# A change to a kernel

A Trainium2 kernel in raw Bass. Each change is traced through the code before it is run; then its result is given, and at the end why.

## The inputs

From the reference program:

~~~python
kernel_name = 'mk_adj_ffn_d1_adj_r2_a705f4'
~~~

The reference program's inputs, by name, type and shape:

~~~text
x: float32 [8, 1024, 128]
adj: int32 [8, 1024, 1024]
L0_gnn_weight: float32 [3, 128, 128]
L0_gnn_w_ih: float32 [384, 128]
L0_gnn_w_hh: float32 [384, 128]
L0_gnn_b_ih: float32 [384]
L0_gnn_b_hh: float32 [384]
L0_ffn_Wg: float32 [128, 8]
L0_ffn_bg: float32 [8]
L0_ffn_W1: float32 [8, 128, 256]
L0_ffn_b1: float32 [8, 256]
L0_ffn_W2: float32 [8, 256, 128]
L0_ffn_b2: float32 [8, 128]
~~~

## The kernel

This version passes the check below. Parts that the changes do not touch are left out, as marked.

~~~python
import concourse.bass as bass
from concourse import mybir
from contextlib import ExitStack
F32 = mybir.dt.float32
R32 = mybir.dt.float32r
I32 = mybir.dt.int32
U32 = mybir.dt.uint32
BF16 = mybir.dt.bfloat16
ALU = mybir.AluOpType
ACT = mybir.ActivationFunctionType
AX = mybir.AxisListType.X
ENGINE = mybir.EngineType
P = 128
B = 8
N = 1024
T = N // P
LAYERS = 3
CH = 512
CT = CH // P
EPS = 1e-5
STG = 4
E = 8
# ... lines 23 to 37 stand in the diff
def need(eng, sem, value):
    if value > 0:
        eng.wait_ge(sem, value)
# ... lines 41 to 76 left out
class Memory:
    def __init__(self, nc):
        self.nc = nc
        self.top = (nc.sbuf_base + 31) // 32 * 32
        self.where = {}
    def new(self, name, shape, dt=F32):
        size = 2 if dt == BF16 else 4
# ... lines 84 to 87 left out
        return self.nc.alloc_sbuf_tensor_at(name, shape, dt, offset=self.where[name])
    def over(self, name, shape, dt, below, at=0):
        self.where[name] = self.where[below] + at
        return self.nc.alloc_sbuf_tensor_at(name, shape, dt, offset=self.where[name])
def gnn_ffn(nc, x, adj, weight, w_ih, w_hh, b_ih, b_hh, Wg, bg, W1, b1, W2, b2, out):
    with ExitStack() as whole:
        def sem(name):
            return whole.enter_context(nc.semaphore(name))
        psum = whole.enter_context(nc.psum_tensor("banks", [P, 8, CH], F32))
        mem = Memory(nc)
        sb = mem.new
        sorted_x = [nc.dram_tensor(f"sorted_x{r}", (RS, P), F32, kind="Internal").ap() for r in range(ROUNDS)]
        sorted_y = [nc.dram_tensor(f"sorted_y{r}", (TILES[r] * CH, P), F32, kind="Internal").ap() for r in range(ROUNDS)]
# ... lines 101 to 109 stand in the diff
        slots = sb("slots", [P, B * T * TOP], I32)
        y_rows = sb("y_rows", [P, B * T * TOP], I32)
        zeros = sb("zeros", [P, 1, P])
        b1_all = sb("b1_all", [P, E * HC])
        stage = sb("stage", [P, STG, N], I32)
        A = [sb(f"A{i}", [P, T, N], R32) for i in range(2)]
        hT = [sb(f"hT{i}", [P, 2, CH]) for i in range(2)]
        hT_hi = [sb(f"hT_hi{i}", [P, 2, CH], R32) for i in range(2)]
        hT_lo = [sb(f"hT_lo{i}", [P, 2, CH], R32) for i in range(2)]
        hN_hi = [sb(f"hN_hi{i}", [P, T, P], R32) for i in range(2)]
        hN_lo = [sb(f"hN_lo{i}", [P, T, P], R32) for i in range(2)]
        ag_hi = [sb(f"ag_hi{i}", [P, CH], R32) for i in range(2)]
        ag_lo = [sb(f"ag_lo{i}", [P, CH], R32) for i in range(2)]
        rt = [sb(f"rt{i}", [P, CH]) for i in range(2)]
# ... lines 124 to 138 left out
        xrT = sb("xrT", [P, 2, CH])
# ... lines 140 to 149 left out
        beats = sb("beats", [P, T, E, E], BF16)
        ties = sb("ties", [P, T, E, E], BF16)
        before = sb("before", [P, E, E], BF16)
# ... lines 153 to 156 left out
        rank = mem.over("rank", [P, T, E], F32, "pos")
        region = sb("region", [P, T, E])
        keep_count = sb("keep_count", [P, B])
        high_row = sb("high_row", [P, T])
# ... lines 161 to 172 stand in the diff
        edges = sb("edges", [P, E])
        tile_no_i = mem.over("tile_no_i", [P, MOST], I32, "xr0")
        full_i = mem.over("full_i", [P, KT], I32, "xr0", 256)
# ... lines 176 to 226 stand in the diff
        wT = zt[1][:, 0:384].rearrange("p (i e) -> p i e", i=3)
        wihT = zh[0][:, 0:384]
        brow = zh[1][0:6, 0:P]
        bg_row = rt[0][0:1, 384:384 + E]
# ... lines 231 to 251 left out
        ag_full = sem("ag_full")
# ... lines 253 to 256 left out
        hn_full = sem("hn_full")
        in_full = sem("in_full")
        r_done = sem("r_done")
        z_done = sem("z_done")
# ... lines 261 to 265 left out
        h_done = sem("h_done")
# ... lines 267 to 281 left out
        padded = sem("padded")
        w1_in = sem("w1_in")
# ... lines 284 to 289 stand in the diff
        y_rows_made = sem("y_rows_made")
        xg_in = [sem(f"xg_in{i}") for i in range(3)]
        xt_full = sem("xt_full")
        x_hi = sem("x_hi")
        x_lo = sem("x_lo")
# ... lines 295 to 304 stand in the diff
        sum_step = sem("sum_step")
        summed = sem("summed")
        out_stored = [sem(f"out_stored{i}") for i in range(2)]
        late_hi = sem("late_hi")
        late_lo = sem("late_lo")
        id_bf = sem("id_bf")
# ... lines 311 to 316 left out
        d_gelu = sem("d_gelu")
        d_masked = [sem(f"d_masked{c}") for c in range(HC)]
# ... lines 319 to 325 left out
        passed_by = {e: sem(f"passed_{e}") for e in ("sp", "pool", "act", "dve", "pe")}
        def of(table, m):
            return table[0:1, m:m + 1]
        def hidden(l, what):
            return what[0] if l == 0 else what[1]
        def x2_tile(b, t, n=1):
            v = x2[:, T * b + t:T * b + t + n, :]
            return v.rearrange("p o d -> p (o d)") if n == 1 else v
        STRETCH = [(0, FIRST_TILE[1]), (FIRST_TILE[1], M)]
        LATE = {s: LAST - 1 + s for s in range(2)}
        def steps(s):
# ... lines 337 to 352 stand in the diff
        block = whole.enter_context(nc.Block())
        @block.sync
        def _(sp):
            av = adj.rearrange("b (t p) n -> b t p n", p=P)
            def rows(b, t):
                need(sp, a_made, 8 * b + t - STG + 1)
                sp.dma_start(stage[:, t % STG, :], av[b, t, :, :]).then_inc(stage_in[t % STG], 16)
            def pads(r):
                sp.wait_ge(tab_done, r + 1)
# ... lines 362 to 369 stand in the diff
                    r = round_at(m)
# ... lines 371 to 390 stand in the diff
            for t in range(T):
                rows(0, t)
            for b in range(LAST - 1):
                for t in range(T):
                    rows(b + 1, t)
                if b == 0:
# ... lines 397 to 408 stand in the diff
            for n in steps(0):
                for r in PADS_AT:
# ... lines 411 to 415 left out
                if n == -2:
                    sp.wait_ge(prep_lo, LAST + 1)
# ... lines 418 to 427 stand in the diff
                step(1, n)
                if n == STRETCH[1][0]:
                    sp.dma_start(b2_raw[:, :], b2).then_inc(b2_raw_in, 16)
# ... lines 431 to 437 stand in the diff
                sp.dma_start(out.rearrange("b (t p) d -> b p t d", p=P)[LAST, :, CT * c:CT * c + CT, :],
                             x2_tile(LAST, CT * c, CT)).then_inc(late_stored, 16)
            for p in range(2):
                sp.wait_ge(out_stored[p], 16 * ((LAST + 1 - p) // 2))
            sp.wait_ge(late_stored, 32)
        @block.gpsimd
        def _(pool):
            nc.gpsimd.memset(mhalf[:, :], -0.5).then_inc(id_made, 1)
            nc.gpsimd.memset(ident[:, :], 0.0).then_inc(id_made, 1)
# ... lines 447 to 495 left out
            def gather(q, first, end):
                r = round_of(q)
                if q == FIRST_GRAPH[r] and first == 0:
                    pool.wait_ge(y_rows_made, r + 1)
                    for k in range(2):
                        pool.wait_ge(y_stored[k], 16 * ((FIRST_TILE[r + 1] + 1 - k) // 2))
                    pool.sem_inc(passed_by["pool"], 1)
                if q == 0 and first == 0:
                    pool.wait_ge(a_made, 8 * B)
                need(pool, summed, 2 * (q - 1))
                pool.sem_inc(passed_by["pool"], 1)
                for t in range(first, end):
                    for j in range(TOP):
                        at = W * q + TOP * t + j
# ... lines 510 to 515 stand in the diff
                        keep(b, l, c)
                        if l == 2 and c == 0:
# ... lines 518 to 529 left out
            nc.gpsimd.iota(full_i[:, :], pattern=[[CH, KT]], base=0, channel_multiplier=0).then_inc(tables_made, 1)
            nc.gpsimd.iota(edges_i[:, :], pattern=[[REG, E]], base=0, channel_multiplier=0).then_inc(tables_made, 1)
# ... lines 532 to 537 left out
            for q in range(3):
                gather(q, 0, T)
# ... lines 540 to 547 stand in the diff
            act.dma_start(w_raw, weight.rearrange("i d e -> d i e")).then_inc(w_loaded, 16)
# ... lines 549 to 590 left out
            def graph(b):
                more = b < LAST
                for l in range(LAYERS):
                    for c in range(2):
                        n = chunk_no(b, l, c)
                        act.wait_ge(ag_full, n + 1)
                        need(act, in_full, n - 1)
                        nc.scalar.activation(ag_hi[c][:, :], AG[c], ACT.Copy).then_inc(ag_his, 1)
# ... lines 599 to 601 left out
                    for c in range(2):
                        n = chunk_no(b, l, c)
                        act.wait_ge(r_full, n + 1)
                        need(act, h_done, n - 1)
# ... lines 606 to 612 stand in the diff
                        if l == 2 and more:
                            input_turned(b + 1, c)
                        if l == 2 and c == 1 and b in HEAD:
                            step(HEAD[b], STRETCH[HEAD[b]][0] - 2)
# ... lines 617 to 619 left out
                        nc.scalar.activation(rt[c][:, :], rt[c][:, :], ACT.Tanh, bias=bcol[:, 2:3]).then_inc(n_done, 1)
# ... lines 621 to 628 left out
            def step(s, n):
                m = n + 2
# ... lines 631 to 653 stand in the diff
                for c in range(2):
                    if i == AT[s]["result"][c]:
                        turned(LATE[s], c, TRF)
                        if s == 1:
                            act.wait_ge(tr_free, turn("result", LAST, c) + 1)
                            nc.scalar.activation(xd_hi[:, c, :], xrT[:, c, :], ACT.Copy).then_inc(late_hi, 1)
                if s == 1 and i == AT[s]["scores"] + 1:
                    act.wait_ge(h_done, 6 * B)
                    nc.scalar.activation(ident_bf[:, :], ident[:, :], ACT.Copy).then_inc(id_bf, 1)
            def unit(u):
                k = u % 2
                c2, e = UNITS[u]
                for c in range(HC):
# ... lines 667 to 673 stand in the diff
                    nc.scalar.activation(g_hi[k][c], gm[k][c], ACT.Copy).then_inc(d_hi[c], 1)
            def turn_back(c2):
                act.wait_ge(d_down, E * c2 + E)
                nc.scalar.activation(yT[c2][:, :], YT[c2], ACT.Copy).then_inc(yT_made, 1)
# ... lines 678 to 698 left out
        def _(dve):
# ... lines 700 to 715 left out
            def convert(b, t):
                dve.wait_ge(stage_in[t % STG], 16 * (2 * b + t // STG + 1))
                if t == 0:
                    need(dve, ag_full, 6 * (b - 1))
                nc.vector.tensor_scalar(A[b % 2 if b < LAST else 0][:, t, :], stage[:, t % STG, :], 0, None,
                                        ALU.not_equal).then_inc(a_made, 1)
# ... lines 722 to 743 left out
            def break_ties(b):
                m = 7 * b
                lower = before[:, :, :].rearrange("p (o i) j -> p o (i j)", o=1).to_broadcast([P, T, E * E])
# ... lines 747 to 762 left out
            def places(b, tr):
                m = 8 * b
                at = turn("count", b)
# ... lines 766 to 793 left out
            def then(ins):
                tabs[0] += 1
                ins.then_inc(tab, 1)
                dve.wait_ge(tab, tabs[0])
            def first_tiles(r):
                z = scratch[r]
                count = counts[:, FIRST_GRAPH[r + 1] - 1, :]
                then(nc.vector.tensor_tensor(z.over[:, :, :], count.rearrange("p (e o) -> p e o", o=1).to_broadcast([P, E, KT]),
                                             full[:, :].rearrange("p (o k) -> p o k", o=1).to_broadcast([P, E, KT]), ALU.is_gt))
                then(nc.vector.tensor_reduce(z.tiles_of[:, :], z.over[:, :, :], AX, ALU.add))
                mine = z.tiles_of[:, :].rearrange("p (o j) -> p o j", o=1).to_broadcast([P, E, E])
# ... lines 805 to 824 stand in the diff
                then(nc.vector.tensor_tensor(tab_pad[:, E * r:E * r + E], count, edges[:, :], ALU.add))
                dve.sem_inc(tab_done, 1)
            def result_rows(r):
                at = slice(W * FIRST_GRAPH[r], W * FIRST_GRAPH[r + 1])
# ... lines 829 to 833 left out
                nc.vector.tensor_copy(row_in[:, 0:n], slots[:, at]).then_inc(row_step, 1)
# ... lines 835 to 845 left out
            def node_major_lo(b, l, c):
                dve.wait_ge(tok_hi, 4 * b + 2 * l + c + 1)
                nc.vector.tensor_tensor(hN_lo[1][:, CT * c:CT * c + CT, :], TR[c].rearrange("p (t d) -> p t d", t=CT),
                                        f32(hN_hi[1][:, CT * c:CT * c + CT, :]), ALU.subtract).then_inc(tr_free, 1)
# ... lines 850 to 853 left out
            def split_first():
                dve.wait_ge(w1_in, 16)
                dve.wait_ge(ag_full, 6 * (LAST - 1))
# ... lines 857 to 867 stand in the diff
                for h in range(2):
                    t = slice(CT * h, CT * h + CT)
                    nc.vector.tensor_tensor(got[:, p, t, 0, :], got[:, p, t, 0, :], got[:, p, t, 1, :], ALU.add).then_inc(sum_step, 1)
                for h in range(2):
                    t = slice(CT * h, CT * h + CT)
                    dve.wait_ge(sum_step, 2 * q + h + 1)
                    nc.vector.tensor_tensor(x2_tile(q, CT * h, CT), x2_tile(q, CT * h, CT), got[:, p, t, 0, :], ALU.add).then_inc(summed, 1)
            def totals(kind, at):
                for q in sorted(SUMS_AT):
                    if SUMS_AT[q] == (kind, at):
                        total(q)
            def graph(b):
                more = b < LAST
                for l in range(LAYERS):
# ... lines 882 to 885 left out
                    for c in range(2):
                        n = chunk_no(b, l, c)
                        dve.wait_ge(ag_his, n + 1)
                        nc.vector.tensor_tensor(ag_lo[c][:, :], AG[c], f32(ag_hi[c][:, :]), ALU.subtract).then_inc(ag_los, 1)
                    if l == 0 and 1 <= b < LAST:
                        for c in range(2):
# ... lines 892 to 899 stand in the diff
                        dve.wait_ge(hn_full, n + 1)
                        nc.vector.scalar_tensor_tensor(out=rt[c][:, :], in0=HN, scalar=bcol[:, 5:6],
                                                       in1=rt[c][:, :], op0=ALU.add, op1=ALU.mult).then_inc(t_done, 1)
                        dve.wait_ge(t_done, n + 1)
                        dve.wait_ge(in_full, n + 1)
                        nc.vector.tensor_tensor(rt[c][:, :], IN, rt[c][:, :], ALU.add).then_inc(t2_done, 1)
                        if b == LAST:
                            dve.wait_ge(z_done, n + 1)
# ... lines 908 to 951 left out
            expert = {}
            def step(s, n):
                first, end = STRETCH[s]
                late = LATE[s]
                i = n - first
# ... lines 957 to 986 stand in the diff
                    if i == AT[s]["last"][c]:
                        residual(late, c, TRF)
# ... lines 989 to 997 left out
                if s == 1 and i == AT[s]["result"][1] + 1:
                    dve.wait_ge(late_hi, 2)
                    for c in range(2):
                        nc.vector.tensor_tensor(xd_lo[:, c, :], xrT[:, c, :], f32(xd_hi[:, c, :]), ALU.subtract).then_inc(late_lo, 1)
# ... lines 1002 to 1007 left out
                if n == RESULT_ROWS_AT[0]:
                    result_rows(0)
                if s == 0:
# ... lines 1011 to 1023 stand in the diff
                nc.vector.tensor_copy(b2_hi[:, :], b2_raw[:, :]).then_inc(b2_step, 1)
                dve.wait_ge(b2_step, 1)
                nc.vector.tensor_tensor(b2_lo[:, :], b2_raw[:, :], f32(b2_hi[:, :]), ALU.subtract).then_inc(b2_step, 1)
            def unit(u):
                k = u % 2
                for c in range(HC):
# ... lines 1030 to 1036 stand in the diff
            def late_total(c2):
                dve.wait_ge(yB_full, c2 + 1)
                nc.vector.tensor_tensor(x2_tile(LAST, CT * c2, CT), YB[c2].rearrange("p (t d) -> p t d", t=CT),
                                        x2_tile(LAST, CT * c2, CT), ALU.add).then_inc(late_summed, 1)
# ... lines 1041 to 1063 left out
            for l in range(LAYERS):
                src = fused[l][:, 0:384].rearrange("p (i e) -> p i e", i=3)
                ins = nc.vector.tensor_tensor(wi_lo[:, l, :, :], src, f32(wi_hi[:, l, :, :]), ALU.subtract)
# ... lines 1067 to 1081 left out
            for n in body(1):
                step(1, n)
                if n == STRETCH[1][1] - 2:
                    small_bias()
            for u in range(len(UNITS)):
# ... lines 1087 to 1095 stand in the diff
                at = turn(kind, b, c)
                need(pe, tr_free, at if alone else at - 1)
                for t in range(CT):
                    ins = nc.tensor.transpose(tr[:, P * t:P * t + P], src(t), ident[:, :])
                ins.then_inc(tr_full, 1)
            def output_turn(kind, b, l, c, tr, alone=False):
                pe.wait_ge(h_done, chunk_no(b, l, c) + 1)
# ... lines 1103 to 1109 left out
            def scores(b, tr, alone=False):
                at = turn("scores", b)
# ... lines 1112 to 1116 left out
            def count(b, tr, alone=False):
                at = turn("count", b)
# ... lines 1119 to 1207 left out
            def step(s, n):
                i = n - STRETCH[s][0]
                late = LATE[s]
# ... lines 1211 to 1220 stand in the diff
                    p = m % 2
                    pe.wait_ge(w1_set, m + 1)
# ... lines 1223 to 1233 stand in the diff
                    pe.wait_ge(prep_lo, B)
                    pe.wait_ge(a_made, 8 * LAST + CT)
                    pe.wait_ge(x_lo, STRETCH[0][1])
                    aggregate(LAST, 0, 0, 0)
                    pe.wait_ge(g_made, 2 * STRETCH[0][1] - 1)
# ... lines 1239 to 1260 stand in the diff
                for c in range(2):
                    if i == AT[s]["last"][c]:
                        output_turn("last", late, 2, c, TRF, True)
# ... lines 1264 to 1273 left out
            def unit_up(u):
# ... lines 1275 to 1283 left out
                for c in range(HC):
                    need(pe, d_gelu, HC * u + c - 1)
                    at = HC * e + c
                    hi, lo = w1_all[:, e, P * c:P * c + P], w1_all[:, e, HC * P + P * c:HC * P + P * c + P]
# ... lines 1288 to 1290 left out
            def unit_down(u):
                k = u % 2
# ... lines 1293 to 1299 stand in the diff
            def turn_back(c2):
                pe.wait_ge(yT_made, c2 + 1)
                for t in range(CT):
# ... lines 1303 to 1329 left out
            pe.wait_ge(x_lo, M)
# ... lines 1331 to 1333 left out
                sel_rows(c2)
            for c in range(HC):
# ... lines 1336 to 1341 stand in the diff
                nc.tensor.matmul(YT[c2], b2_lo[:, :], selT[:, c2, :], start=False, stop=False)
            for u in range(len(UNITS) + 1):
                if u < len(UNITS):
# ... lines 1345 to 1367 left out
~~~

## The check

Each version is built for the chip and then run in the instruction-level simulator with its race detector on. The run must end, and the outputs must be finite and agree with the reference within bounds. A version can fail by a data race, a semaphore race, a deadlock, NaN or inf, wrong values, a read of memory that it has not written, or a refusal by the build. The simulator fills memory that was never written with NaN and refuses most reads of bytes that still belong to an earlier tile. The race detector takes semaphore waits and drains, with what follows from them, as order. Queue order serves between TensorE's matmuls and transposes, except in the row-tile case below; on another engine it does not order a compute instruction's write after an earlier compute instruction's read, whatever the distance. It also counts as data races, when nothing orders them, two engines on one PSUM bank and 32-partition quadrant, reads included; two matmuls from different row tiles of one tiling mode into one bank and quadrant; and two Pool instructions in which different Q7 cores both read or both write the same 16 partitions, the cores being counted from each operand's start partition. A wait on an engine's compute instruction covers its earlier compute instructions. Most reads of SBUF or PSUM bytes last written under another tensor's name are refused, padding included.

## Change 1, to the kernel above

~~~diff
--- before.py
+++ after.py
@@ -23,15 +23,18 @@
 HC = 2
 TOP = 2
 WW = 2 * HC * P
+SUB = 512
+PARTS = CH // SUB
+ST = SUB // P
 ROUND_GRAPHS = (5, 2)
 ROUNDS = len(ROUND_GRAPHS)
 FIRST_GRAPH = [sum(ROUND_GRAPHS[:r]) for r in range(ROUNDS + 1)]
-REG = max(ROUND_GRAPHS) * N + CH
-TILES = [n * N * TOP // CH + E - 1 for n in ROUND_GRAPHS]
+REG = max(ROUND_GRAPHS) * N + SUB
+TILES = [(n * N * TOP // SUB + E - 1 + PARTS - 1) // PARTS for n in ROUND_GRAPHS]
 FIRST_TILE = [sum(TILES[:r]) for r in range(ROUNDS + 1)]
 M = FIRST_TILE[-1]
 SPARE = E * REG
-RS = SPARE + CH
+RS = SPARE + SUB
 LAST = B - 1
 def f32(ap):
     return ap.bitcast(F32)
@@ -101,9 +104,9 @@
         def bank(i):
             return psum[:, i, :]
         AG, (R, Z, HN, IN), TR = [bank(0), bank(1)], [bank(2), bank(3), bank(4), bank(5)], [bank(6), bank(7)]
-        XT, U, TRF = bank(0), [bank(1), bank(4)], bank(7)
+        XT, U, TRF = [bank(0), bank(3)], [bank(1), bank(4)], bank(7)
         MASK, YT, YB = [bank(0), bank(7)], [bank(2), bank(3)], [bank(5), bank(6)]
-        Y = [psum[:, 5:7, :], psum[:, 2:4, :]]
+        Y = [bank(5).rearrange("p (t d) -> p t d", t=CT), bank(2).rearrange("p (t d) -> p t d", t=CT)]
         x2 = sb("x2", [P, B * T, P])
         ident = sb("ident", [P, P])
         mhalf = sb("mhalf", [P, T])
@@ -161,12 +164,12 @@
         both_rows = sb("both_rows", [P, T])
         rows_now = sb("rows_now", [P, T, TOP], I32)
         counts = sb("counts", [P, B, E])
-        KT = max(ROUND_GRAPHS) * N // CH
-        MOST = max(TILES)
+        KT = max(ROUND_GRAPHS) * N // SUB
+        MOST = max(TILES) * PARTS
         W = T * TOP
         unused = sb("unused", [P, ROUNDS, E])
-        tab_e = sb("tab_e", [P, M], I32)
-        tab_x = sb("tab_x", [P, M], I32)
+        tab_e = sb("tab_e", [P, M * PARTS], I32)
+        tab_x = sb("tab_x", [P, M * PARTS], I32)
         tab_pad = sb("tab_pad", [P, ROUNDS * E], I32)
         tile_no = sb("tile_no", [P, MOST])
         full = sb("full", [P, KT])
@@ -176,51 +179,52 @@
         edges_i = mem.over("edges_i", [P, E], I32, "xr0", 512)
         K = T * N * 4 // 8
         w1_all = A[1][:, 0:4, :].rearrange("p t n -> p (t n)").rearrange("p (e w) -> p e w", e=E)
-        w2_all = A[1][:, 4:8, :].rearrange("p t n -> p (t n)").rearrange("p (e c s d) -> p e c s d", e=E, c=HC, s=2)
-        raw = mem.over("w_raw_all", [P, 2, E * HC * P], F32, "stage")
-        w1_raw = raw[:, 0, :].rearrange("p (e h) -> p e h", e=E)
-        w2_raw = raw[:, 1, :].rearrange("p (e c d) -> p e c d", e=E, c=HC)
+        w1_raw = mem.over("w1_raw", [P, E, HC * P], F32, "stage")[:, :, :]
+        w2_all = mem.over("w2_all", [P, E, HC, P], F32, "A1", 4 * K)
         got = mem.over("got", [P, 2, T, TOP, P], F32, "stage")
         b2_all = mem.over("b2_all", [P, E, P], F32, "xn")
-        w1 = [A[0][:, 4, WW * i:WW * i + WW] for i in range(2)]
-        g = [[rt[c][:, :] for c in range(HC)], [mem.over(f"g1{c}", [P, CH], F32, "A0", 6 * K + c * K // 2)[:, :] for c in range(HC)]]
-        xg = [mem.over(f"xg{i}", [P, CT, P], F32, "A0", 7 * K + i * K // 2) for i in range(2)]
+        w1 = [hN_hi[1][:, :, :].rearrange("p (h t) d -> p h (t d)", h=2), hN_lo[1][:, :, :].rearrange("p (h t) d -> p h (t d)", h=2)]
+        g = [[rt[c][:, :] for c in range(HC)], [mem.over(f"g1{c}", [P, CH], F32, "hT_hi1", c * K // 2)[:, :] for c in range(HC)]]
+        xg = [mem.over(f"xg{i}", [P, CT, P], F32, "hT_lo1", i * K // 2) for i in range(2)]
         xg.append(mem.over("xg2", [P, CT, P], F32, "zt1"))
         yo = [mem.over(f"yo{i}", [P, CT, P], F32, f"zh{i}") for i in range(2)]
         xT_hi, xT_lo = ag_hi, ag_lo
-        g_hi = [[hT_hi[1][:, c, :] for c in range(HC)], [hN_hi[1][:, CT * c:CT * c + CT, :].rearrange("p t d -> p (t d)") for c in range(HC)]]
-        g_lo = [[hT_lo[1][:, c, :] for c in range(HC)], [hN_lo[1][:, CT * c:CT * c + CT, :].rearrange("p t d -> p (t d)") for c in range(HC)]]
+        row_in = mem.over("row_in", [P, max(ROUND_GRAPHS) * W], F32, "zt0")
+        row_gone = mem.over("row_gone", [P, max(ROUND_GRAPHS) * W], F32, "zt0", max(ROUND_GRAPHS) * W * 4)
+        row_less = mem.over("row_less", [P, max(ROUND_GRAPHS) * W, E - 1], BF16, "beats")
         xd_hi, xd_lo = hT_hi[0], hT_lo[0]
         ident_bf = mem.over("ident_bf", [P, P], BF16, "hN_hi0")
         b2_raw = mem.over("b2_raw", [E, P], F32, "hN_hi0", 512)
         b2_hi = mem.over("b2_hi", [E, P], R32, "hN_hi0", 1024)
         b2_lo = mem.over("b2_lo", [E, P], R32, "hN_hi0", 1536)
         selT = mem.over("selT", [E, 2, CH], R32, "hN_lo0")
-        gm = [[mem.over(f"gm{i}{c}", [P, CH], F32, "A0", (2 * i + c) * K // 2)[:, :] for c in range(HC)] for i in range(2)]
-        yT = [mem.over(f"yT{i}", [P, CH], F32, "A0", 2 * K + i * K // 2) for i in range(2)]
-        row_in = mem.over("row_in", [P, MOST * 8], F32, "zt0")
-        row_gone = mem.over("row_gone", [P, MOST * 8], F32, "zt0", MOST * 32)
+        w2_hi = mem.over("w2_hi", [P, E, HC, P], R32, "A1", 6 * K)
+        w2_lo = mem.over("w2_lo", [P, E, HC, P], R32, "A0")
+        gm = [[mem.over(f"gm{i}{c}", [P, CH], F32, "A0", 2 * K + (2 * i + c) * K // 2)[:, :] for c in range(HC)] for i in range(2)]
+        yT = [mem.over(f"yT{i}", [P, CH], F32, "A0", 4 * K + i * K // 2) for i in range(2)]
+        gd = [[rt[c][:, :] for c in range(HC)], [mem.over(f"gd1{c}", [P, CH], F32, "A0", 5 * K + c * K // 2)[:, :] for c in range(HC)]]
+        g_hi = [[hT_hi[1][:, c, :] for c in range(HC)], [hN_hi[1][:, CT * c:CT * c + CT, :].rearrange("p t d -> p (t d)") for c in range(HC)]]
+        g_lo = [[hT_lo[1][:, c, :] for c in range(HC)], [hN_lo[1][:, CT * c:CT * c + CT, :].rearrange("p t d -> p (t d)") for c in range(HC)]]
         class Scratch:
-            def __init__(self, below, at):
+            def __init__(self, below, at=0):
                 self.taken = at
-                def part(name, *shape):
-                    v = mem.over(f"{name}_{below}", [P, *shape], F32, below, self.taken)
-                    size = 4
+                def part(name, dt, *shape):
+                    v = mem.over(f"{name}_{below}", [P, *shape], dt, below, self.taken)
+                    size = 2 if dt == BF16 else 4
                     for s in shape:
                         size *= s
                     self.taken += (size + 31) // 32 * 32
                     return v
-                self.over = part("over", E, KT)
-                self.tiles_of = part("tiles_of", E)
-                self.begins = part("begins", E)
-                self.lower = part("lower", E, E)
-                self.passed = part("passed", MOST, E)
-                self.skipped = part("skipped", MOST, E)
-                self.expert_of = part("expert_of", MOST)
-                self.row_of = part("row_of", MOST)
+                self.over = part("over", F32, E, KT)
+                self.tiles_of = part("tiles_of", F32, E)
+                self.begins = part("begins", F32, E)
+                self.lower = part("lower", F32, E, E)
+                self.passed = part("passed", BF16, MOST, E)
+                self.skipped = part("skipped", BF16, MOST, E)
+                self.expert_of = part("expert_of", F32, MOST)
+                self.row_of = part("row_of", F32, MOST)
                 assert self.taken <= at + K
-        scratch = [Scratch("A1", 7 * K)] + [Scratch("A0", 5 * K)] * (ROUNDS - 1)
-        row_less = mem.over("row_less", [P, max(ROUND_GRAPHS) * W, E - 1], BF16, "A0", scratch[1].taken)
+        scratch = [Scratch("A1", 7 * K)] + [Scratch("xrT")] * (ROUNDS - 1)
         w_raw = rt[0][:, 0:384].rearrange("p (i e) -> p i e", i=3)
         wih_raw = rt[1][:, 0:384].rearrange("p (i e) -> p i e", i=3)
         whh_raw = zt[0][:, 0:384].rearrange("p (i e) -> p i e", i=3)
@@ -284,6 +288,8 @@
         w2_in = sem("w2_in")
         w_high = sem("w_high")
         w_low = sem("w_low")
+        w2_high = sem("w2_high")
+        w2_low = sem("w2_low")
         b1_in = sem("b1_in")
         b2_in = sem("b2_in")
         row_step = sem("row_step")
@@ -295,10 +301,7 @@
         w1_set = sem("w1_set")
         u_full = sem("u_full")
         g_made = sem("g_made")
-        g_his = [sem(f"g_his{c}") for c in range(HC)]
-        g_los = sem("g_los")
         down = sem("down")
-        y_biased = sem("y_biased")
         yo_made = sem("yo_made")
         y_stored = [sem(f"y_stored{i}") for i in range(2)]
         got_in = [sem(f"got_in{i}") for i in range(2)]
@@ -337,16 +340,22 @@
             return range(STRETCH[s][0] - 4, STRETCH[s][1] + 1)
         def turned_at(s, m):
             return (m - STRETCH[s][0]) % 2
+        def y_bank(s, m):
+            return Y[(STRETCH[s][1] - 1 - m) % 2]
+        def part(h, size):
+            return slice(size * h, size * h + size)
         HEAD = {LAST - 1: 0, LAST: 1}
         def body(s):
             return range(STRETCH[s][0] - 1, STRETCH[s][1] + 1)
         def there(s, m):
             return STRETCH[s][0] <= m < STRETCH[s][1]
         TABLES_AT = {1: 18}
-        RESULT_ROWS_AT = {0: 19, 1: 20}
+        RESULT_ROWS_AT = {0: 14, 1: 19}
         PADS_AT = {1: {20: (0, 1), 21: (2, 3), 22: (4, 5), 23: (6, 7)}}
-        SUMS_AT = {0: ('G', 1), 1: ('G', 2), 2: ('F', 29), 3: ('F', 34), 4: ('F', 39), 5: ('D', 8), 6: ('D', 14)}
-        CONVERT_AT = (21, 22, 23, 24)
+        SUMS_AT = {0: ("G", 1), 1: ("G", 2), 2: ("F", FIRST_TILE[1] + 3), 3: ("F", FIRST_TILE[1] + 8),
+                   4: ("P", 0), 5: ("P", 1), 6: ("P", 2)}
+        CONVERT_AT = (5, 6, 7, 8, 9, 10, 11, 14)
+        SPLIT_AT = (17, FIRST_TILE[1] + 4)
         AT = ({"last": (2, 3), "norm": 4, "apply": 6, "result": (8, 9), "scores": 11, "count": 15},
               {"last": (-1, 0), "norm": 1, "apply": 3, "result": (5, 6), "scores": 8})
         UNITS = [(c, e) for c in range(2) for e in range(E)]
@@ -362,8 +371,8 @@
                 sp.sem_inc(passed_by["sp"], 1)
             def pad(r, e):
                 row = nc.values_load(of(tab_pad, E * r + e), engines=[ENGINE.SP], min_val=0, max_val=SPARE)
-                sp.dma_start(sorted_x[r][bass.ds(row, CH), :].rearrange("(p t) d -> p t d", p=P),
-                             zeros[:, :, :].to_broadcast([P, CT, P])).then_inc(padded, 16)
+                sp.dma_start(sorted_x[r][bass.ds(row, SUB), :].rearrange("(p t) d -> p t d", p=P),
+                             zeros[:, :, :].to_broadcast([P, ST, P])).then_inc(padded, 16)
             def step(s, n):
                 m = n + 4
                 if there(s, m):
@@ -371,20 +380,24 @@
                     if m == FIRST_TILE[r]:
                         sp.wait_ge(padded, 16 * (ROUNDS + E * (r + 1)))
                         sp.wait_ge(scattered, 16 * TOP * T * FIRST_GRAPH[r + 1])
-                    if m == STRETCH[s][0]:
-                        sp.wait_ge(ag_full, 6 * (LAST + s))
-                    if m in (STRETCH[s][0] + (2 - STRETCH[s][0]) % 3, ):
-                        sp.wait_ge(h_done, 6 * (LAST + s))
+                    if m < STRETCH[s][0] + 3:
+                        if m % 3 < 2:
+                            sp.wait_ge(hn_full, 6 * (LAST + s) - 1 + m % 3)
+                        else:
+                            sp.wait_ge(h_done, 6 * (LAST + s))
                     need(sp, xt_full, m - 2)
                     sp.sem_inc(passed_by["sp"], 1)
-                    row = nc.values_load(of(tab_x, m), engines=[ENGINE.SP], min_val=0, max_val=SPARE)
-                    sp.dma_start(xg[m % 3][:, :, :], sorted_x[r][bass.ds(row, CH), :].rearrange("(p t) d -> p t d", p=P)).then_inc(xg_in[m % 3], 16)
+                    for h in range(PARTS):
+                        row = nc.values_load(of(tab_x, PARTS * m + h), engines=[ENGINE.SP], min_val=0, max_val=SPARE)
+                        sp.dma_start(xg[m % 3][:, part(h, ST), :],
+                                     sorted_x[r][bass.ds(row, SUB), :].rearrange("(p t) d -> p t d", p=P)).then_inc(xg_in[m % 3], 16)
                 m = n - 1
                 if there(s, m):
                     r = round_at(m)
                     at = CH * (m - FIRST_TILE[r])
                     sp.wait_ge(yo_made, m + 1)
-                    sp.dma_start(sorted_y[r][at:at + CH, :].rearrange("(p t) d -> p t d", p=P), yo[m % 2][:, :, :]).then_inc(y_stored[m % 2], 16)
+                    sp.dma_start(sorted_y[r][at:at + CH, :].rearrange("(h p t) d -> p h t d", h=PARTS, p=P),
+                                 yo[m % 2][:, :, :].rearrange("p (h t) d -> p h t d", h=PARTS)).then_inc(y_stored[m % 2], 16)
             def store(q):
                 sp.wait_ge(summed, 2 * q + 2)
                 sp.dma_start(out.rearrange("b (t p) d -> b p t d", p=P)[q, :, :, :], x2_tile(q, 0, T)).then_inc(out_stored[q % 2], 16)
@@ -397,12 +410,13 @@
                     sp.dma_start(x2[:, 2 * T:B * T, :], x.rearrange("b (t p) d -> p (b t) d", p=P)[:, 2 * T:B * T, :]).then_inc(x_in[2], 16)
             sp.wait_ge(a_made, 8 * LAST)
             sp.dma_start(w1_raw, W1.rearrange("e d h -> d e h")).then_inc(w1_in, 16)
-            sp.dma_start(w2_raw, W2.rearrange("e (c h) d -> h e c d", h=P)).then_inc(w2_in, 16)
+            sp.wait_ge(ag_full, 6 * (LAST - 1))
+            sp.dma_start(w2_all[:, :, :, :], W2.rearrange("e (c h) d -> h e c d", h=P)).then_inc(w2_in, 16)
             sp.dma_start(b1_all[:, :], b1.rearrange("e (c j) -> j (e c)", j=P), allow_slow_non_contiguous=True).then_inc(b1_in, 16)
             sp.wait_ge(tables_made, 4)
             for r in range(ROUNDS):
                 sp.dma_start(sorted_x[r][SPARE:RS, :].rearrange("(p t) d -> p t d", p=P),
-                             zeros[:, :, :].to_broadcast([P, CT, P])).then_inc(padded, 16)
+                             zeros[:, :, :].to_broadcast([P, ST, P])).then_inc(padded, 16)
             pads(0)
             for e in range(E):
                 pad(0, e)
@@ -418,10 +432,10 @@
                     sp.wait_ge(tr_full, turn("in", LAST, 1) + 1)
                     sp.dma_start(b2_all[:, :, :], b2.rearrange("(o e) d -> o e d", o=1).to_broadcast([P, E, P])).then_inc(b2_in, 16)
                 if n == 0:
-                    sp.wait_ge(w_low, 2)
+                    sp.wait_ge(w_low, 1)
                     for t in range(STG):
                         rows(LAST, t)
-                for i, at in enumerate(CONVERT_AT):
+                for i, at in enumerate(CONVERT_AT[0:T - STG]):
                     if n == at + 2:
                         rows(LAST, STG + i)
             for n in steps(1):
@@ -431,7 +445,7 @@
                 for q in [k for k, v in SUMS_AT.items() if v[0] == "F" and v[1] == n - 1 or v == ("G", n - FIRST_TILE[1] + 3)]:
                     store(q)
             for q in range(LAST):
-                if SUMS_AT[q][0] == "D":
+                if SUMS_AT[q][0] == "P":
                     store(q)
             for c in range(2):
                 sp.wait_ge(late_summed, c + 1)
@@ -510,6 +524,16 @@
                         nc.gpsimd.indirect_dma_start(
                             out=got[:, q % 2, t, j, :], out_offset=None, in_=sorted_y[r],
                             in_offset=bass.IndirectOffsetOnAxis(ap=y_rows[:, at:at + 1].bitcast(U32), axis=0)).then_inc(got_in[q % 2], 16)
+            def total(q):
+                p = q % 2
+                pool.wait_ge(got_in[p], 16 * W * (q // 2 + 1))
+                for h in range(2):
+                    t = slice(CT * h, CT * h + CT)
+                    nc.gpsimd.tensor_tensor(got[:, p, t, 0, :], got[:, p, t, 0, :], got[:, p, t, 1, :], ALU.add).then_inc(sum_step, 1)
+                for h in range(2):
+                    t = slice(CT * h, CT * h + CT)
+                    pool.wait_ge(sum_step, 2 * q + h + 1)
+                    nc.gpsimd.tensor_tensor(x2_tile(q, CT * h, CT), x2_tile(q, CT * h, CT), got[:, p, t, 0, :], ALU.add).then_inc(summed, 1)
             def graph(b):
                 for l in range(LAYERS):
                     for c in range(2):
@@ -540,8 +564,12 @@
             gather(3, 0, 2)
             scale(LAST)
             gather(3, 2, T)
-            for q in range(4, LAST):
-                gather(q, 0, T)
+            gather(4, 0, T)
+            total(4)
+            gather(5, 0, T)
+            gather(6, 0, T)
+            total(5)
+            total(6)
         @block.scalar
         def _(act):
             act.dma_start(x2[:, 0:T, :], x.rearrange("b (t p) d -> b p t d", p=P)[0, :, :, :]).then_inc(x_in[0], 16)
@@ -606,7 +634,7 @@
                         if b == 0 and l == 0:
                             act.wait_ge(w_split, 4)
                         if b == LAST and l == 0 and c == 0:
-                            act.wait_ge(g_los, 2 * STRETCH[0][1])
+                            act.wait_ge(down, STRETCH[0][1])
                         nc.scalar.activation(rt[c][:, :], R, ACT.Sigmoid, bias=brz[:, 0:1]).then_inc(r_done, 1)
                         act.wait_ge(z_full, n + 1)
                         nc.scalar.activation(zt[c][:, :], Z, ACT.Sigmoid, bias=brz[:, 1:2]).then_inc(z_done, 1)
@@ -631,23 +659,21 @@
                 if there(s, m):
                     act.wait_ge(xt_full, m + 1)
                     need(act, u_full, 2 * m - 2)
-                    nc.scalar.activation(xT_hi[turned_at(s, m)][:, :], XT, ACT.Copy).then_inc(x_hi, 1)
+                    nc.scalar.activation(xT_hi[turned_at(s, m)][:, :], XT[turned_at(s, m)], ACT.Copy).then_inc(x_hi, 1)
                 m = n + 1
                 if there(s, m):
                     p = m % 2
-                    e = nc.values_load(of(tab_e, m), engines=[ENGINE.Activation], min_val=0, max_val=E - 1)
+                    e = [nc.values_load(of(tab_e, PARTS * m + h), engines=[ENGINE.Activation], min_val=0, max_val=E - 1) for h in range(PARTS)]
                     act.sem_inc(passed_by["act"], 1)
-                    bias = b1_all[:, :].rearrange("p (e c) -> p e c", e=E)[:, bass.ds(e, 1), :]
+                    bias = [b1_all[:, :].rearrange("p (e c) -> p e c", e=E)[:, bass.ds(e[h], 1), :] for h in range(PARTS)]
+                    need(act, down, m - 1)
+                    if m == STRETCH[s][0]:
+                        act.wait_ge(h_done, 6 * (LAST + s))
                     for c in range(HC):
                         act.wait_ge(u_full, 2 * m + c + 1)
-                        need(act, g_los, 2 * m + c - 3)
-                        if m == STRETCH[s][0]:
-                            act.wait_ge(h_done, 6 * (LAST + s))
-                        nc.scalar.activation(g[p][c], U[c], ACT.Gelu, bias=bias[:, 0, c:c + 1]).then_inc(g_made, 1)
-                    need(act, down, m - 1)
-                    for c in range(HC):
-                        act.wait_ge(g_made, 2 * m + c + 1)
-                        nc.scalar.activation(g_hi[p][c], g[p][c], ACT.Copy).then_inc(g_his[c], 1)
+                        for h in range(PARTS):
+                            ins = nc.scalar.activation(g[p][c][:, part(h, SUB)], U[c][:, part(h, SUB)], ACT.Gelu, bias=bias[h][:, 0, c:c + 1])
+                        ins.then_inc(g_made, 1)
                 i = n - STRETCH[s][0]
                 if i == AT[s]["apply"]:
                     apply(LATE[s])
@@ -667,7 +693,7 @@
                     act.wait_ge(d_up, HC * u + c + 1)
                     need(act, d_masked[c], u - 1)
                     at = HC * e + c
-                    nc.scalar.activation(g[k][c], U[c], ACT.Gelu, bias=b1_all[:, at:at + 1]).then_inc(d_gelu, 1)
+                    nc.scalar.activation(gd[k][c], U[c], ACT.Gelu, bias=b1_all[:, at:at + 1]).then_inc(d_gelu, 1)
                 for c in range(HC):
                     act.wait_ge(d_masked[c], u + 1)
                     need(act, d_down, u - 1)
@@ -805,20 +831,20 @@
                 then(nc.vector.tensor_tensor(z.lower[:, :, :], before[:, :, :], mine, ALU.mult))
                 then(nc.vector.tensor_reduce(z.begins[:, :], z.lower[:, :, :], AX, ALU.add))
                 then(nc.vector.tensor_tensor(z.begins[:, :], z.begins[:, :], z.tiles_of[:, :], ALU.add))
-                then(nc.vector.tensor_scalar(unused[:, r, :], z.tiles_of[:, :], -float(CH), float(REG), ALU.mult, ALU.add))
+                then(nc.vector.tensor_scalar(unused[:, r, :], z.tiles_of[:, :], -float(SUB), float(REG), ALU.mult, ALU.add))
             def table_rows(r):
                 z = scratch[r]
-                NT = TILES[r]
+                NT = TILES[r] * PARTS
                 count = counts[:, FIRST_GRAPH[r + 1] - 1, :]
                 nr = tile_no[:, 0:NT].rearrange("p (n o) -> p n o", o=1).to_broadcast([P, NT, E])
                 er = z.begins[:, :].rearrange("p (o e) -> p o e", o=1).to_broadcast([P, NT, E])
                 ur = unused[:, r, :].rearrange("p (o e) -> p o e", o=1).to_broadcast([P, NT, E])
-                at = slice(FIRST_TILE[r], FIRST_TILE[r + 1])
+                at = slice(PARTS * FIRST_TILE[r], PARTS * FIRST_TILE[r + 1])
                 then(nc.vector.tensor_tensor(z.passed[:, 0:NT, :], nr, er, ALU.is_ge))
                 then(nc.vector.tensor_tensor(z.skipped[:, 0:NT, :], z.passed[:, 0:NT, :], ur, ALU.mult))
                 nc.vector.tensor_reduce(z.expert_of[:, 0:NT], z.passed[:, 0:NT, :], AX, ALU.add)
                 then(nc.vector.tensor_reduce(z.row_of[:, 0:NT], z.skipped[:, 0:NT, :], AX, ALU.add))
-                then(nc.vector.scalar_tensor_tensor(out=z.row_of[:, 0:NT], in0=tile_no[:, 0:NT], scalar=float(CH), in1=z.row_of[:, 0:NT],
+                then(nc.vector.scalar_tensor_tensor(out=z.row_of[:, 0:NT], in0=tile_no[:, 0:NT], scalar=float(SUB), in1=z.row_of[:, 0:NT],
                                                     op0=ALU.mult, op1=ALU.add))
                 nc.vector.tensor_scalar(tab_x[:, at], z.row_of[:, 0:NT], float(SPARE), None, ALU.min)
                 nc.vector.tensor_scalar(tab_e[:, at], z.expert_of[:, 0:NT], float(E - 1), None, ALU.min)
@@ -857,11 +883,13 @@
                 nc.vector.tensor_copy(w1_all[:, :, 0:HC * P], w1_raw).then_inc(w_high, 1)
                 dve.wait_ge(w_high, 1)
                 nc.vector.tensor_tensor(w1_all[:, :, HC * P:2 * HC * P], w1_raw, f32(w1_all[:, :, 0:HC * P]), ALU.subtract).then_inc(w_low, 1)
-            def split_second():
-                dve.wait_ge(w2_in, 16)
-                nc.vector.tensor_copy(w2_all[:, :, :, 0, :], w2_raw).then_inc(w_high, 1)
-                dve.wait_ge(w_high, 2)
-                nc.vector.tensor_tensor(w2_all[:, :, :, 1, :], w2_raw, f32(w2_all[:, :, :, 0, :]), ALU.subtract).then_inc(w_low, 1)
+            def split_second(i):
+                if i == 0:
+                    dve.wait_ge(w2_in, 16)
+                    nc.vector.tensor_copy(w2_hi[:, :, :, :], w2_all[:, :, :, :]).then_inc(w2_high, 1)
+                else:
+                    dve.wait_ge(w2_high, 1)
+                    nc.vector.tensor_tensor(w2_lo[:, :, :, :], w2_all[:, :, :, :], f32(w2_hi[:, :, :, :]), ALU.subtract).then_inc(w2_low, 1)
             def total(q):
                 p = q % 2
                 dve.wait_ge(got_in[p], 16 * W * (q // 2 + 1))
@@ -892,8 +920,6 @@
                             residual(b - 1, c, TR[c])
                     if l == 2:
                         converts(b, 6)
-                        if b == LAST - 1:
-                            split_second()
                     for c in range(2):
                         n = chunk_no(b, l, c)
                         dve.wait_ge(r_done, n + 1)
@@ -957,30 +983,25 @@
                 m = n - 1
                 if there(s, m):
                     p = m % 2
-                    y = Y[p].rearrange("p h (t s d) -> p (h t) s d", t=2, s=2)
                     dve.wait_ge(down, m + 1)
                     need(dve, y_stored[p], 16 * (m // 2))
-                    nc.vector.tensor_tensor(yo[p][:, :, :], y[:, :, 1, :], b2_all[:, bass.ds(expert[m], 1), :].to_broadcast([P, CT, P]),
-                                            ALU.add).then_inc(y_biased, 1)
-                    dve.wait_ge(y_biased, m + 1)
-                    nc.vector.tensor_tensor(yo[p][:, :, :], y[:, :, 0, :], yo[p][:, :, :], ALU.add).then_inc(yo_made, 1)
+                    for h in range(PARTS):
+                        ins = nc.vector.tensor_tensor(yo[p][:, part(h, ST), :], y_bank(s, m)[:, part(h, ST), :],
+                                                      b2_all[:, bass.ds(expert[m][h], 1), :].to_broadcast([P, ST, P]), ALU.add)
+                    ins.then_inc(yo_made, 1)
                 m = n + 2
                 if there(s, m):
                     k = m % 2
                     dve.wait_ge(x_hi, m + 1)
                     j = turned_at(s, m)
-                    nc.vector.tensor_tensor(xT_lo[j][:, :], XT, f32(xT_hi[j][:, :]), ALU.subtract).then_inc(x_lo, 1)
-                    e = expert[m] = nc.values_load(of(tab_e, m), engines=[ENGINE.DVE], min_val=0, max_val=E - 1)
+                    nc.vector.tensor_tensor(xT_lo[j][:, :], XT[j], f32(xT_hi[j][:, :]), ALU.subtract).then_inc(x_lo, 1)
+                    expert[m] = [nc.values_load(of(tab_e, PARTS * m + h), engines=[ENGINE.DVE], min_val=0, max_val=E - 1) for h in range(PARTS)]
                     need(dve, u_full, 2 * m - 2)
                     dve.sem_inc(passed_by["dve"], 1)
-                    nc.vector.tensor_copy(w1[k], f32(w1_all[:, bass.ds(e, 1), :].rearrange("p o c -> p (o c)"))).then_inc(w1_set, 1)
-                m = n + 1
-                if there(s, m):
-                    p = m % 2
-                    for c in range(HC):
-                        dve.wait_ge(g_his[c], m + 1)
-                        need(dve, down, m - 1)
-                        nc.vector.tensor_tensor(g_lo[p][c], g[p][c], f32(g_hi[p][c]), ALU.subtract).then_inc(g_los, 1)
+                    for h in range(PARTS):
+                        e = expert[m][h]
+                        ins = nc.vector.tensor_copy(w1[k][:, h, :], f32(w1_all[:, bass.ds(e, 1), :].rearrange("p o c -> p (o c)")))
+                    ins.then_inc(w1_set, 1)
                 if s == 0 and i == 1:
                     places(LAST - 2, TRF)
                 for c in range(2):
@@ -1011,13 +1032,8 @@
                     for t, at in enumerate(CONVERT_AT):
                         if n == at:
                             convert(LAST, t)
-                    if n == end - 2:
-                        dve.wait_ge(u_full, 2 * end)
-                        for t in (4, 5):
-                            convert(LAST, t)
-                    if n == end - 1:
-                        for t in (6, 7):
-                            convert(LAST, t)
+                if n in SPLIT_AT:
+                    split_second(SPLIT_AT.index(n))
                 totals("F", n)
             def small_bias():
                 dve.wait_ge(b2_raw_in, 16)
@@ -1030,7 +1046,7 @@
                     dve.wait_ge(d_gelu, HC * u + c + 1)
                     dve.wait_ge(mask_full, u + 1)
                     need(dve, d_lo[c], u - 1)
-                    nc.vector.tensor_tensor(gm[k][c], MASK[k], g[k][c], ALU.mult).then_inc(d_masked[c], 1)
+                    nc.vector.tensor_tensor(gm[k][c], MASK[k], gd[k][c], ALU.mult).then_inc(d_masked[c], 1)
                 for c in range(HC):
                     dve.wait_ge(d_hi[c], u + 1)
                     nc.vector.tensor_tensor(g_lo[k][c], gm[k][c], f32(g_hi[k][c]), ALU.subtract).then_inc(d_lo[c], 1)
@@ -1087,9 +1103,7 @@
                 unit(u)
                 if u == E + 1:
                     late_total(0)
-                totals("D", u)
             late_total(1)
-            totals("D", len(UNITS))
         @block.tensor
         def _(pe):
             def turns(kind, b, c, tr, src, alone):
@@ -1211,10 +1225,12 @@
                 m = n + 2
                 if there(s, m):
                     k = m % 2
-                    pe.wait_ge(xg_in[m % 3], 16 * (m // 3 + 1))
-                    need(pe, x_lo, m)
+                    pe.wait_ge(xg_in[m % 3], 16 * PARTS * (m // 3 + 1))
+                    need(pe, x_lo, m - 1)
+                    if m == STRETCH[s][0] + 1:
+                        pe.wait_ge(z_done, 6 * (LAST + s))
                     for t in range(CT):
-                        ins = nc.tensor.transpose(XT[:, P * t:P * t + P], xg[m % 3][:, t, :], ident[:, :])
+                        ins = nc.tensor.transpose(XT[turned_at(s, m)][:, P * t:P * t + P], xg[m % 3][:, t, :], ident[:, :])
                     ins.then_inc(xt_full, 1)
                 m = n + 1
                 if there(s, m):
@@ -1223,11 +1239,13 @@
                     pe.wait_ge(x_lo, m + 1)
                     if m == STRETCH[s][0]:
                         pe.wait_ge(t_done, 6 * (LAST + s))
+                    j = turned_at(s, m)
                     for c in range(HC):
                         need(pe, g_made, 2 * m + c - 1)
-                        hi, lo = w1[p][:, P * c:P * c + P], w1[p][:, HC * P + P * c:HC * P + P * c + P]
-                        for j, (w, v) in enumerate(((hi, xT_hi), (hi, xT_lo), (lo, xT_hi))):
-                            ins = nc.tensor.matmul(U[c], w, v[turned_at(s, m)][:, :], start=(j == 0), stop=(j == 2))
+                        for h in range(PARTS):
+                            hi, lo = w1[p][:, h, P * c:P * c + P], w1[p][:, h, HC * P + P * c:HC * P + P * c + P]
+                            for i3, (w, v) in enumerate(((hi, xT_hi), (hi, xT_lo), (lo, xT_hi))):
+                                ins = nc.tensor.matmul(U[c][:, part(h, SUB)], w, v[j][:, part(h, SUB)], start=(i3 == 0), stop=(i3 == 2))
                         ins.then_inc(u_full, 1)
                 m = n
                 if s == 0 and m == STRETCH[0][1] - 1:
@@ -1239,22 +1257,19 @@
                     aggregate(LAST, 0, 1, 0)
                 if there(s, m):
                     k = m % 2
-                    e = nc.values_load(of(tab_e, m), engines=[ENGINE.PE], min_val=0, max_val=E - 1)
-                    pe.wait_ge(g_los, 2 * m + 2)
+                    e = [nc.values_load(of(tab_e, PARTS * m + h), engines=[ENGINE.PE], min_val=0, max_val=E - 1) for h in range(PARTS)]
+                    pe.wait_ge(g_made, 2 * m + 2)
                     need(pe, yo_made, m - 1)
                     if m == STRETCH[s][0]:
                         pe.wait_ge(t2_done, 6 * (LAST + s))
-                        pe.wait_ge(z_done, 6 * (LAST + s))
-                        pe.wait_ge(w_low, 2)
+                        pe.wait_ge(r_done, 6 * (LAST + s))
+                        pe.wait_ge(w2_in, 16)
                     pe.sem_inc(passed_by["pe"], 1)
-                    y = Y[k].rearrange("p h (t w) -> p (h t) w", t=2)
                     for t in range(CT):
-                        rows = slice(P * t, P * t + P)
                         for c in range(HC):
-                            for gh in (g_hi, g_lo):
-                                ins = nc.tensor.matmul(y[:, t, :], gh[k][c][:, rows],
-                                                       w2_all[:, bass.ds(e, 1), c, :, :].rearrange("p o s d -> p (o s d)"),
-                                                       start=(c == 0 and gh is g_hi), stop=(c == HC - 1 and gh is g_lo))
+                            ins = nc.tensor.matmul(y_bank(s, m)[:, t, :], g[k][c][:, P * t:P * t + P],
+                                                   w2_all[:, bass.ds(e[t // ST], 1), c, :].rearrange("p o d -> p (o d)"),
+                                                   start=(c == 0), stop=(c == HC - 1))
                     ins.then_inc(down, 1)
                 if s == 0 and i == 0:
                     count(LAST - 2, TRF, True)
@@ -1293,7 +1308,7 @@
                 c2, e = UNITS[u]
                 for c in range(HC):
                     pe.wait_ge(d_lo[c], u + 1)
-                    hi, lo = w2_all[:, e, c, 0, :], w2_all[:, e, c, 1, :]
+                    hi, lo = w2_hi[:, e, c, :], w2_lo[:, e, c, :]
                     for j, (w, v) in enumerate(((hi, g_hi), (hi, g_lo), (lo, g_hi))):
                         ins = nc.tensor.matmul(YT[c2], w, v[k][c], start=False, stop=(e == E - 1 and c == HC - 1 and j == 2))
                 ins.then_inc(d_down, 1)
@@ -1336,6 +1351,7 @@
                 pe.wait_ge(g_made, 2 * M)
             pe.wait_ge(yo_made, M)
             pe.wait_ge(b2_step, 2)
+            pe.wait_ge(w2_low, 1)
             for c2 in range(2):
                 pe.wait_ge(selT_made, c2 + 1)
                 nc.tensor.matmul(YT[c2], b2_hi[:, :], selT[:, c2, :], start=True, stop=False)
~~~

### Trace

**1. The diff, hunk by hunk.**
- Constants: `SUB`=512, `PARTS`=1, `ST`=4.
- Banks: `XT` becomes banks 0 and 3. `Y` becomes bank 5 and bank 2.
- Tables: sizes are written in `SUB`.
- Overlays: `w2_all`, `w2_hi`, `w1`, `g`, `xg`, `row_less`, `row_in`, `Scratch`, `w2_lo`, `gm`, `yT`, `gd`.
- Semaphores: `w2_high` and `w2_low` are new. `g_his`, `g_los` and `y_biased` go.
- Schedules: `RESULT_ROWS_AT`, `SUMS_AT`, `CONVERT_AT`, `SPLIT_AT`, `y_bank`, `part`.
- SP: new `xg` waits; W2 is loaded straight into `A1`; row loads move.
- Pool: a new `total(q)` for q=4, 5, 6.
- ACT: gelu only, waiting on `down`; units write `gd`.
- DVE: BF16 tables, `split_second(i)`, one-step `yo`, the w1 copy, earlier converts, no "D" totals.
- PE: two XT banks, a down product in plain fp32, units on `w2_hi`/`w2_lo`, a wait on `w2_low`.

**2. Sizes.** `TILES` = 20+7 = 27 and 8+7 = 15, so `M`=42, as before. `REG`=5632, `KT`=10 and `MOST`=27 are unchanged too. K=4096 bytes. Scratch takes 320+32+32+256+448+448+128+128 = 1792 bytes, under K and inside `xrT` (4096). BF16 `passed` holds 0 or 1. `skipped` holds multiples of 512 up to 11·512, exact in BF16, and its reduction output is F32.

**3. A0 and A1 overlays.** A1: w1 0–4K, `w2_all` 4K–6K, `w2_hi` 6K–8K. Scratch 0 sits at 7K, but round 0's tables precede n=17, when `split_second(0)` writes. A0: `w2_lo` 0–2K, `gm` 2K–4K, `yT` 4K–5K, `gd1` 5K–6K; these are disjoint. `w2_lo` is written at n=31, after graph 7's aggregates. The W2 load waits `ag_full, 6 * (LAST - 1)`, which covers graph 5, the last reader of A1.

**4. Early converts.** `convert(LAST, 0)` at n=5 writes A0, last read by graph 6's aggregates. Is `ag_full` ≥ 36 enough? DVE has already waited for `down` of stretch 0, and PE issued those products after graph 6's aggregates. A wait on an engine's compute instruction covers its earlier compute instructions. SP at n=7 needs `a_made` ≥ 57, which DVE gives at n=5; convert t=4 at n=9 then finds its row. No cycle arises.

**5. xg on hT_lo1.** m=0 waits `hn_full` ≥ 41, m=1 waits 42, and m=2 (zt1) waits `h_done` ≥ 42. Stretch 1: m=27 waits 47, m=28 waits 48, m=29 waits `h_done` 48. Each half of `hT_lo1` is released by its own chunk, provided HN is the last reader of the hidden operand; that product is left out.

**6. g and w1.** Gelu m=2 into `rt` waits `down` ≥ 1, so tile 0 has been read. Gelu m=41 waits 40, covering tile 39. `g1` lies on `hT_hi1`, protected by `h_done` at the stretch's first tile. The w1 copy for m=0 writes `hN_hi[1]` after DVE's layer-2 `ag_his` waits, so the aggregates are finished. Later copies need `u_full` ≥ 2m-2. The copy shape is [P,512] on both sides.

**7. PSUM.** XT m=1 takes bank 3 after `z_done`; m=2 takes bank 0 after `x_lo` ≥ 1. Y: m=0 takes bank 5 ((26-0)%2=0) after `t2_done`; m=1 takes bank 2, and `r_done` was awaited at m=0; m=2 waits `yo_made` ≥ 1. The last tile, m=26, uses bank 5. Does graph 7's R product into bank 2 meet tile 25's read? DVE's `ag_los` of graph 7 follows all its `yo` reads. The unseen R product presumably waits for tile 25's read. The fp32 down product has fp32 on both sides.

**8. row_less.** It takes 80·7·2 = 1120 bytes over `beats`, whose 1024 bytes end where `ties` starts, so 96 bytes spill over. At n=14 this rests on DVE having finished with both after scores at 11. Those lines are left out, so nothing is claimed.

**9. Totals.** DVE's `total` runs q=2 at n=30 and q=3 at n=27+8=35. Both engines' versions end their adds with `.then_inc(sum_step, 1)` and `.then_inc(summed, 1)`, and both wait `sum_step` ≥ 2q+h+1. Is Pool's `total(4)` ordered after DVE's `total(3)`?
- Pool runs `gather(3, 2, T)`, `gather(4, 0, T)`, `total(4)`.
- `gather(4)` waits `summed` ≥ 2·(4-1) = 6, which means q=0, 1, 2 only. The round waits apply only at q=0 and q=5.
- `total(4)` waits `got_in[0]` ≥ 16·16·3 = 768, which is Pool's own gathers of q=0, 2, 4. Nothing there mentions q=3, which uses `got_in[1]`.
- `summed` ≥ 8 is first required by `gather(5)`, after `total(4)`.

**10. Consequence.** `sum_step` is 6 after q=2. Pool's first two adds raise it without order against DVE's two adds of q=3. DVE then waits for 7 and 8, and Pool's increments can meet these. If Pool is early, sum_step reads 8 before DVE's adds have finished, so DVE's final add could read `got` unfinished. Pool's wait for 9 can likewise be met by a mix of DVE's and Pool's increments. In `summed`, SP's `store(3)` waits for 8, which a Pool increment for q=4 can also help to reach. Gathers for q=4 can start once DVE passes n=30, five tiles ahead of `total(3)`, so the overlap is likely in time and is unordered in any case.

**11. Other Pool matters.** `tensor_tensor` on Pool takes SBUF operands only and starts at partition 0, so each Q7 core stays on its own partitions. q=5 and q=6 follow on one engine: `gather(5)` waits 8 and `gather(6)` waits 10, so these bring no second incrementer.

**12. Weighing.** The unseen places (`break_ties`, the HN order) give no finding. The printed lines leave `sum_step` and `summed` incremented by two engines with no order between `total(3)` and `total(4)`. The data hazards on `got` and `x2` follow from that ambiguity. The forecast is a semaphore race on `sum_step` in stretch 1.

Verdict before the run: it fails with a semaphore race (chance of passing: 10 in 100).

### Result

The version failed with a semaphore race.

~~~text
SemaphoreRace: Pool (I-2269) increments semaphore 181:sum_step from 8 to 9 and is not ordered after DVE (I-7736)'s wait for it >= 7, which can be met by DVE (I-7733) (incremented it to 7) and also by this update: on hardware the wait may pass after either.
~~~

## Trying a fix

Steps 9 and 10 found it: Pool's 8-to-9 increment of `sum_step` is `total(4)`'s first; DVE's wait for 7 and increment to 7 belong to `total(3)`. Pool's `total` must first wait for `summed` to reach `2 * q`, which also orders the increments of `summed`.

~~~diff
--- before.py
+++ after.py
@@ -527,4 +527,5 @@
             def total(q):
                 p = q % 2
+                pool.wait_ge(summed, 2 * q)
                 pool.wait_ge(got_in[p], 16 * W * (q // 2 + 1))
                 for h in range(2):
~~~

For q=4 the wait needs 8, which DVE's last add of `total(3)` gives after both its `sum_step` waits. `total(3)` needs only gathers that Pool issued earlier, so no cycle forms, and `gather(5, 0, T)` asks for 8 anyway. For q=5 and 6 the counts 10 and 12 are Pool's own. The remaining risk is a hidden second fault in the overlays, the `hN_hi[1]` reuse or the unseen `row_less` order. Chance of passing: 80 in 100.

The patched version passed the check.

The run confirms that the added wait closes the reported race on `sum_step`, and no second fault showed; the patched version was not run on a chip. It cures the fault. What it gives up is the overlap of `total(4)` with `total(3)`, though their first adds work on different halves of `got`. For q=5 it adds nothing, since `gather(6, 0, T)` already waits for 10; for q=6 it also holds the first adds behind `total(5)`. No other printed place needs mending.

## Why change 1 failed

The message's rule decides: a wait may not be met by an increment that it did not count and that is ordered neither after it nor after the increments it counted. Before the change only DVE ran `total`, so its queue and its own waits kept the count of each semaphore in order.

Chip harm is unclear. The guard on DVE's read of its own `got` result would be lost, but one DVE instruction stands between each write and read, and the Trainium skill's VectorE page reports that one intervening operation removed the stale read in measurements.

The trace in hindsight. Step 9 decided it, by finding that nothing Pool waits for before `total(4)` covers q=3.

Step 12 goes too far in "The data hazards on `got` and `x2` follow". For `got`, only the lost guard on DVE's own read, named in step 10, follows. For `x2` it is false, and step 10's worry about `store(3)` falls with it: `store(3)` comes after SP's wait for `yo_made` 36, which DVE gives at n=36, behind `total(3)`. `gather(5)`, which refills the half of `got` that `total(3)` reads, likewise waits in round 1 for every `y_stored`.

Step 10's mix for Pool's wait for 9 is real but harmless: DVE supplies at most 8, so one Pool add is always included.

Steps 5 and 8 rested on left-out lines, and step 7 guessed with "presumably"; the failing result does not settle them, but the patched version keeps those lines and the check found no fault in them.

To carry over. When part of a loop moves from one engine to another, check each semaphore that both copies now increment: an increment that can also meet a wait of either copy, in place of one that the wait counted, needs an order after that wait or after the increments which the wait counted. A semaphore of its own for each engine also serves.
